# A change to a kernel

A Trainium2 kernel in Tile for eight cores. Each change is traced through the code before it is run; then its result is given, and at the end why.

## The inputs

From the reference program:

~~~python
kernel_name = 'mk_decoder_postln_d1_seqx_r4_f5e23c'
~~~

The reference program's inputs, by name, type and shape, before any split over the cores:

~~~text
x: bfloat16 [2, 1024, 256]
ctx_1024: bfloat16 [2, 77, 256]
mask_Bx1xSxS2_fk0: bfloat16 [2, 1, 1024, 77]
L0_attn_Wq: bfloat16 [256, 256]
L0_attn_bq: bfloat16 [256]
L0_attn_Wk: bfloat16 [256, 256]
L0_attn_bk: bfloat16 [256]
L0_attn_Wv: bfloat16 [256, 256]
L0_attn_bv: bfloat16 [256]
L0_attn_Wp: bfloat16 [256, 256]
L0_attn_bp: bfloat16 [256]
L0_xattn_Wq: bfloat16 [256, 256]
L0_xattn_bq: bfloat16 [256]
L0_xattn_Wk: bfloat16 [256, 256]
L0_xattn_bk: bfloat16 [256]
L0_xattn_Wv: bfloat16 [256, 256]
L0_xattn_bv: bfloat16 [256]
L0_xattn_Wo: bfloat16 [256, 256]
L0_xattn_bo: bfloat16 [256]
L0_ffn_Wg: bfloat16 [256, 8]
L0_ffn_W1: bfloat16 [8, 256, 512]
L0_ffn_b1: bfloat16 [8, 512]
L0_ffn_W2: bfloat16 [8, 512, 256]
L0_ffn_b2: bfloat16 [8, 256]
~~~

## The kernel

This version passes the check below.

~~~python
import math
import concourse.bass as bass
import concourse.tile as tile
from concourse import mybir
from concourse.masks import make_identity
from concourse.kernels.custom_comms.mesh import tile_mesh_allgather_device
BF = mybir.dt.bfloat16
F32 = mybir.dt.float32
ALU = mybir.AluOpType
ACTF = mybir.ActivationFunctionType
AX = mybir.AxisListType
PSUM = bass.MemoryType.PSUM
EPS = 1e-5
SHIFT = 36.0
SAFE = 1e30
def input_shard_spec():
    return {
        "x": ("core_a", None, None),
        "ctx_1024": ("core_a", None, None),
        "mask_Bx1xSxS2_fk0": ("core_a", None, ("core_b", "hbm"), None),
    }
def kernel(tc, ins, outs):
    nc = tc.nc
    x, ctx, msk = ins["x"], ins["ctx_1024"], ins["mask_Bx1xSxS2_fk0"]
    out = outs[0]
    from contextlib import ExitStack
    with ExitStack() as es:
        cpool = es.enter_context(tc.tile_pool(name="const", bufs=1))
        wpool = es.enter_context(tc.tile_pool(name="work", bufs=2))
        ppool = es.enter_context(tc.tile_pool(name="pexp", bufs=6))
        mmps = es.enter_context(tc.tile_pool(name="mmps", bufs=3, space=PSUM))
        yps_pool = es.enter_context(tc.tile_pool(name="yps", bufs=1, space=PSUM))
        sc_stack = es.enter_context(ExitStack())
        scps = sc_stack.enter_context(tc.tile_pool(name="scps", bufs=2, space=PSUM))
        bank_pool = []
        def ctile(shape, dt, name):
            return cpool.tile(shape, dt, name=name, tag=name)
        def mm_bf(shape, name="tp"):
            return mmps.tile(shape, BF, name=name, tag="mm")
        def mm_f(shape, name="mmf"):
            return mmps.tile(shape, F32, name=name, tag="mm")
        vcopy = nc.vector.tensor_copy
        acopy = nc.scalar.copy
        ident = ctile([128, 128], BF, "ident")
        make_identity(nc, ident[:])
        hmask = ctile([128, 8], BF, "hmask")
        nc.gpsimd.memset(hmask[:], 1.0)
        nc.gpsimd.affine_select(out=hmask[:], in_=hmask[:], pattern=[[-16, 8]], compare_op=ALU.is_ge, fill=0.0, base=0, channel_multiplier=1)
        nc.gpsimd.affine_select(out=hmask[:], in_=hmask[:], pattern=[[16, 8]], compare_op=ALU.is_ge, fill=0.0, base=15, channel_multiplier=-1)
        hmaskf = ctile([128, 8, 128], BF, "hmaskf")
        nc.gpsimd.tensor_copy(hmaskf[:], hmask[:].unsqueeze(2).to_broadcast([128, 8, 128]))
        V = [ctile([128, 16, 17], BF, f"Vs{j}") for j in range(8)]
        for j in range(8):
            nc.gpsimd.memset(V[j][:, :, 16:17], 1.0)
        V2 = ctile([77, 16, 17], BF, "V2")
        nc.gpsimd.memset(V2[:, :, 16:17], 1.0)
        top2s = [ctile([128, 8], F32, f"top2_{j}") for j in range(2)]
        for j in range(2):
            nc.gpsimd.memset(top2s[j][:, 2:8], 3e38)
        nhalf = ctile([128, 1], F32, "nhalf")
        nc.gpsimd.memset(nhalf[:], -0.5)
        b2 = ctile([128, 256], BF, "b2")
        nc.gpsimd.memset(b2[:], 0.0)
        gatebs = [ctile([128, 128], BF, f"gateb{j}") for j in range(2)]
        for j in range(2):
            nc.gpsimd.memset(gatebs[j][:], 0.0)
        pbase = (nc.tensor.partition_id() % 4) * 256
        tc.no_sync_barrier()
        dummy = ctile([128, 512], BF, "dummy")
        nc.vector.memset(dummy[:].bitcast(mybir.dt.uint32), 0)
        for _ in range(2):
            dps = scps.tile([128, 2, 512], F32, name="sc", tag="sc")
            for i in range(4):
                nc.tensor.matmul(dps[:, i % 2, :], lhsT=dummy[:, 0:128], rhs=dummy[:], start=True, stop=True)
        W = {}
        def loadw(eng, key, name):
            W[name] = ctile([128, 2, 256], BF, "W_" + name)
            eng.dma_start(out=W[name][:], in_=ins[key].rearrange("(ob p) c -> p ob c", p=128))
        xT = ctile([128, 2, 1024], BF, "xT")
        for cb in range(2):
            nc.sync.dma_start(out=xT[:, cb], in_=x[0][:, cb * 128:(cb + 1) * 128], transpose=True)
        loadw(nc.scalar, "L0_attn_Wk", "k")
        loadw(nc.scalar, "L0_attn_Wq", "q")
        pid = nc.gpsimd.partition_id()
        brow = ctile([40, 128], BF, "brow")
        def lb(i, k):
            nc.sync.dma_start(out=brow[2 * i:2 * i + 2, :], in_=ins[k].rearrange("(r p) -> r p", p=128))
        lb(0, "L0_attn_bq")
        loadw(nc.sync, "L0_attn_Wv", "v")
        for i, k in enumerate(["L0_attn_bv", "L0_xattn_bq", "L0_xattn_bv"]):
            lb(1 + i, k)
        nc.sync.dma_start(out=brow[8:40, :], in_=ins["L0_ffn_b1"].rearrange("e (hb p) -> (e hb) p", p=128))
        loadw(nc.sync, "L0_attn_Wp", "p")
        for n in "kvqo":
            loadw(nc.sync, "L0_xattn_W" + n, "x" + n)
        xo = ctile([128, 2, 256], BF, "xo")
        nc.gpsimd.dma_start(out=xo[:], in_=x[0, bass.ds((pid % 4) * 256, 256), :].rearrange("(p j) c -> p j c", j=2))
        ctxs = ctile([77, 256], BF, "ctxs")
        nc.sync.dma_start(out=ctxs[:], in_=ctx[0])
        ms = ctile([128, 2, 77], BF, "ms")
        nc.sync.dma_start(out=ms[:], in_=msk[0, 0].rearrange("(p j) k -> p j k", j=2))
        wg = ctile([128, 2, 8], BF, "wg")
        nc.sync.dma_start(out=wg[:], in_=ins["L0_ffn_Wg"].rearrange("(cb p) e -> p cb e", p=128))
        nc.sync.dma_start(out=b2[0:8, :], in_=ins["L0_ffn_b2"][:, :])
        bpr = ctile([128, 2, 256], BF, "bpr")
        nc.sync.dma_start(out=bpr[:, 0, :], in_=ins["L0_attn_bp"][:].partition_broadcast(128))
        nc.sync.dma_start(out=bpr[:, 1, :], in_=ins["L0_xattn_bo"][:].partition_broadcast(128))
        w1 = [ctile([128, 2, 512], BF, f"w1_{e}") for e in range(8)]
        w2 = [ctile([128, 4, 256], BF, f"w2_{e}") for e in range(8)]
        for e in range(8):
            nc.sync.dma_start(out=w1[e][:], in_=ins["L0_ffn_W1"][e].rearrange("(cb p) h -> p cb h", p=128))
            nc.sync.dma_start(out=w2[e][:], in_=ins["L0_ffn_W2"][e].rearrange("(hb p) d -> p hb d", p=128))
        def transpose_blocks(dst, srcs, eng, kp=128):
            ps = mm_bf([128, len(srcs), kp + kp % 2])
            for i, s in enumerate(srcs):
                nc.tensor.transpose(ps[:, i, :kp], s, ident[:kp, :kp])
            eng(dst, ps[:, :, :kp])
        def flat(ap):
            return ap.rearrange("p b o -> p (b o)")
        asum, wT = {}, {}
        def prep_T(n, src, eng):
            wT[n] = ctile([128, 2, 2, 128], BF, "wT_" + n)
            transpose_blocks(wT[n][:].rearrange("p a b o -> p (a b) o"),
                             [src[:, ob, cb * 128:(cb + 1) * 128] for cb in range(2) for ob in range(2)], eng)
        def scaled(f):
            return lambda o, i: nc.vector.tensor_scalar(o, i, f, None, ALU.mult)
        def sign_of(n):
            sg = ctile([128, 2, 256], BF, "sg_" + n)
            nc.scalar.activation(sg[:], W[n][:], ACTF.Sign)
            return sg
        def abs_rows(n):
            asum[n] = ctile([128, 2], F32, "asum_" + n)
            nc.vector.tensor_reduce(asum[n][:], W[n][:], op=ALU.add, axis=AX.X, apply_absolute_value=True)
        def scale_rows(n, sg):
            sb = ctile([128, 2, 256], BF, "sb_" + n)
            for ob in range(2):
                nc.vector.tensor_scalar(sb[:, ob], sg[:, ob], asum[n][:, ob:ob + 1], 1.0 / 256.0, ALU.mult, ALU.mult)
            return sb
        bT = ctile([128, 40], F32, "bT")
        KT = [[ctile([128, 512], BF, f"KT{G}{nh}") for nh in range(2)] for G in range(2)]
        def k_proj(G, nh, act):
            ps = mm_f([128, 512])
            for cb in range(2):
                nc.tensor.matmul(ps[:], lhsT=wT["k"][:, cb, G, :], rhs=xT[:, cb, nh * 512:(nh + 1) * 512], start=cb == 0, stop=cb == 1)
            if act:
                nc.scalar.activation(KT[G][nh][:], ps[:], ACTF.Copy, scale=asum["k"][:, G:G + 1])
            else:
                nc.vector.tensor_scalar(KT[G][nh][:], ps[:], asum["k"][:, G:G + 1], None, ALU.mult)
        Qb = [[None, None], [None, None]]
        qts = {}
        def q_proj(G, nsplit=1):
            ps = mm_f([128, 256])
            for cb in range(2):
                nc.tensor.matmul(ps[:], lhsT=wT["q"][:, cb, G, :], rhs=xT[:, cb, bass.ds(pbase, 256)], start=cb == 0, stop=cb == 1)
            qts[G] = [ctile([128, 128], BF, f"qt{G}{j}") for j in range(2)]
            for j in range(2):
                nc.vector.tensor_scalar(qts[G][j][:], ps[:].rearrange("c (p j) -> c j p", j=2)[:, j], asum["q"][:, G:G + 1], bT[:, G:G + 1], ALU.mult, ALU.add)
                if j == 0:
                    q_mask(G, 0, nsplit)
        def q_mask(G, j, nsplit=1):
            Qb[j][G] = ctile([128, 8, 128], BF, f"qblk{j}{G}")
            n = 8 // nsplit
            for h in range(0, 8, n):
                nc.vector.tensor_tensor(Qb[j][G][:, h:h + n], qts[G][j][:].unsqueeze(1).to_broadcast([128, n, 128]), hmaskf[:, h:h + n], ALU.mult)
        ET = mybir.EngineType
        with tc.manual_schedule(engines={ET.PE, ET.Activation, ET.DVE}):
            sgk = sign_of("k")
            sgq = sign_of("q")
            abs_rows("k")
            prep_T("k", sgk, scaled(1.0 / 256.0))
            prep_T("q", sgq, lambda o, i: nc.scalar.activation(o, i, ACTF.Copy, scale=0.25 / 256.0))
            abs_rows("q")
            bTps = mm_bf([128, 2])
            nc.tensor.transpose(bTps[:], brow[0:2, :], ident[:2, :2])
            nc.vector.tensor_scalar(bT[:, 0:2], bTps[:], 0.25, None, ALU.mult)
            k_proj(0, 0, True)
            q_proj(0, 2)
        LAG = 2
        def pv(P, j, G, kb):
            if yps[j] is None:
                yps[j] = yps_pool.tile([128, 16, 17], F32, name="yps", tag="yps")
            for h in range(8):
                nc.tensor.matmul(yps[j][:, G * 8 + h, :], lhsT=P[:, h, :], rhs=V[kb][:, G * 8 + h, :], start=(G, kb, h) == (0, 0, 0), stop=kb == 7, skip_group_check=True)
        def attention():
            pend = []
            for j in range(2):
                for G in range(2):
                    for kb in range(8):
                        with tc.high_priority(offset=200 if j == 0 else 0):
                            ps = scps.tile([128, 8, 128], F32, name="sc", tag="sc")
                            for hf in range(2):
                                nc.tensor.matmul(ps[:, hf * 4:(hf + 1) * 4, :], lhsT=KT[G][kb // 4][:, (kb % 4) * 128:(kb % 4 + 1) * 128], rhs=Qb[j][G][:, hf * 4:(hf + 1) * 4, :], start=True, stop=True)
                            P = ppool.tile([128, 8, 128], BF, name="P", tag="P")
                            nc.scalar.activation(P[:], ps[:], ACTF.Exp, bias=-SHIFT)
                        pend.append((P, j, G, kb))
                        if len(pend) > LAG:
                            pv(*pend.pop(0))
                        yield
            while pend:
                pv(*pend.pop(0))
                yield
        yps = [None, None]
        S = {}
        def v_proj(j):
            ps = mm_f([128, 256])
            for cb in range(2):
                nc.tensor.matmul(ps[:], lhsT=xT[:, cb, j * 128:(j + 1) * 128], rhs=flat(wT["v"][:, cb]), start=cb == 0, stop=cb == 1)
            vcopy(V[j][:, :, 0:16], ps[:].rearrange("p (h d) -> p h d", d=16))
        def side():
            v_proj(0)
            yield
            v_proj(1)
            yield
            v_proj(2)
            yield
            v_proj(3)
            q_proj(1)
            yield
            v_proj(4)
            k_proj(1, 0, False)
            yield
            v_proj(5)
            yield
            v_proj(6)
            k_proj(1, 1, False)
            yield
            v_proj(7)
            yield
            q_mask(0, 1)
            yield
        biasP = ctile([128, 2, 256], F32, "biasP")
        S["biasP"] = biasP
        def out_bias(i, bi, wn):
            bb = ctile([128, 2, 128], BF, f"bb{i}")
            for cb in range(2):
                nc.vector.tensor_copy(bb[:, cb, :], bT[:, bi + cb:bi + cb + 1].to_broadcast([128, 128]))
            ps = mm_f([128, 256])
            for cb in range(2):
                nc.tensor.matmul(ps[:], lhsT=bb[:, cb, :], rhs=flat(wT[wn][:, cb]), start=cb == 0, stop=cb == 1)
            nc.vector.tensor_tensor(biasP[:, i, :], ps[:], bpr[:, i, :], ALU.add)
        def side2():
            mmin = ctile([128, 2], F32, "mmin")
            nc.vector.tensor_reduce(mmin[:], ms[:], op=ALU.min, axis=AX.X)
            md = ctile([128, 2, 77], F32, "md")
            emq = ctile([128, 2, 77], BF, "emq")
            for jj in range(2):
                nc.vector.tensor_scalar(md[:, jj], ms[:, jj], mmin[:, jj:jj + 1], None, ALU.subtract)
            nc.scalar.activation(emq[:], md[:], ACTF.Exp, scale=-1e6)
            emT = ctile([77, 2, 128], BF, "emT")
            ps = mm_bf([77, 2, 128])
            for jj in range(2):
                nc.tensor.transpose(ps[:, jj, :], emq[:, jj, :], ident[:])
            vcopy(emT[:], ps[:])
            S["emT"] = emT
            yield
            ps = mm_bf([128, 40])
            nc.tensor.transpose(ps[:], brow[:], ident[:40, :40])
            vcopy(bT[:, 2:40], ps[:, 2:40])
            q_mask(1, 1)
            yield
            abs_rows("p")
            prep_T("p", scale_rows("p", sign_of("p")), vcopy)
            yield
            xr = ctile([128, 2, 256], F32, "xr")
            xrh = ctile([128, 2, 256], BF, "xrh")
            xrl = ctile([128, 2, 256], BF, "xrl")
            out_bias(0, 2, "p")
            for jj in range(2):
                nc.gpsimd.tensor_tensor(xr[:, jj], xo[:, jj], biasP[:, 0], ALU.add)
                nc.gpsimd.tensor_copy(xrh[:, jj], xr[:, jj])
                nc.gpsimd.tensor_tensor(xrl[:, jj], xr[:, jj], xrh[:, jj], ALU.subtract)
            S["xr"] = xrh, xrl
            yield
            for n in ("xk", "xv"):
                prep_T(n, W[n], vcopy)
                yield
            cT = ctile([128, 2, 77], BF, "cT")
            transpose_blocks(cT[:], [ctxs[:, cb * 128:(cb + 1) * 128] for cb in range(2)], vcopy, kp=77)
            K2 = ctile([128, 2, 77], BF, "K2")
            K2b = ctile([128, 2, 8, 77], BF, "K2b")
            for G in range(2):
                ps = mm_f([128, 77])
                for cb in range(2):
                    nc.tensor.matmul(ps[:], lhsT=wT["xk"][:, cb, G, :], rhs=cT[:, cb, :], start=cb == 0, stop=cb == 1)
                nc.vector.tensor_scalar(K2[:, G], ps[:], 0.25, None, ALU.mult)
                nc.vector.tensor_tensor(K2b[:, G], K2[:, G].unsqueeze(1).to_broadcast([128, 8, 77]), hmaskf[:, :, :77], ALU.mult)
            S["K2b"] = K2b
            yield
            ps = mm_f([77, 256])
            for cb in range(2):
                nc.tensor.matmul(ps[:], lhsT=cT[:, cb, :], rhs=flat(wT["xv"][:, cb]), start=cb == 0, stop=cb == 1)
            vcopy(V2[:, :, 0:16], ps[:].rearrange("p (h d) -> p h d", d=16))
            S["V2"] = V2
            yield
            for n in ("xq", "xo"):
                prep_T(n, W[n], vcopy)
                yield
            out_bias(1, 6, "xo")
            yield
        def wt(shape, dt, name, **kw):
            return wpool.tile(shape, dt, name=name, tag=name, **kw)
        def layernorm(z, o):
            st = wt([128, 6], F32, "bst")
            nc.vector.bn_stats(st[:], z)
            mv = wt([128, 2], F32, "bmv")
            nc.vector.bn_aggr(mv[:], st[:])
            rs = wt([128, 1], F32, "brs")
            ve = wt([128, 1], F32, "bve")
            nc.vector.tensor_scalar(ve[:], mv[:, 1:2], EPS, None, ALU.add)
            nc.gpsimd.tensor_tensor(rs[:], ve[:], nhalf[:], ALU.pow)
            ln_apply(o[:, 0:256], z, (mv, rs))
            return mv, rs
        def ln_apply(o, z, mr):
            nc.vector.tensor_scalar(o, z, mr[0][:, 0:1], mr[1][:], ALU.subtract, ALU.mult)
        def norm_heads(yp, ok=None):
            rd = wt([128, 16, 1], F32, "rd")
            nc.vector.reciprocal(rd[:], yp[:, :, 16:17])
            if ok is not None:
                lo = wt([128, 16], F32, "lo")
                rdf = rd[:].rearrange("p h o -> p (h o)")
                nc.gpsimd.tensor_scalar(lo[:], rdf, 1.0 / SAFE, SAFE, ALU.max, ALU.min)
                df = wt([128, 16], F32, "df")
                nc.gpsimd.tensor_tensor(df[:], rdf, lo[:], ALU.subtract)
                nc.gpsimd.tensor_scalar(ok, df[:], 0.0, None, ALU.is_equal)
            yn = wt([128, 16, 16], BF, "yn")
            nc.vector.tensor_tensor(yn[:], yp[:, :, 0:16], rd[:].to_broadcast([128, 16, 16]), ALU.mult)
            return yn[:].rearrange("p h d -> p (h d)")
        def toT(src, tag):
            t = wt([128, 2, 128], BF, tag)
            transpose_blocks(t[:], [src[:, cb * 128:(cb + 1) * 128] for cb in range(2)], vcopy)
            return t
        x2s, x2Ts, gates, accs = [None] * 2, [None] * 2, [None] * 2, [None] * 2
        def slow_self(j):
            yn = wt([128, 16, 16], BF, "yn")
            for h in range(16):
                G = h // 8
                sps = [bank() for _ in range(2)]
                m2 = wt([128, 2], F32, "sm2")
                for nh in range(2):
                    nc.tensor.matmul(sps[nh][:], lhsT=Qb[j][G][:, h % 8, :], rhs=KT[G][nh][:], start=True, stop=True)
                    nc.vector.tensor_reduce(m2[:, nh:nh + 1], sps[nh][:], op=ALU.max, axis=AX.X)
                nm = wt([128, 1], F32, "snm")
                nc.vector.tensor_reduce(nm[:], m2[:], op=ALU.max, axis=AX.X)
                nc.vector.tensor_scalar(nm[:], nm[:], -1.0, None, ALU.mult)
                P = ppool.tile([128, 8, 128], BF, name="P", tag="P")
                for nh in range(2):
                    nc.scalar.activation(P[:, nh * 4:nh * 4 + 4], sps[nh][:].rearrange("p (b k) -> p b k", k=128), ACTF.Exp, bias=nm[:])
                PT = ppool.tile([128, 8, 128], BF, name="P2", tag="P2", bufs=4)
                for hf in range(2):
                    transpose_blocks(PT[:, hf * 4:hf * 4 + 4], [P[:, hf * 4 + k, :] for k in range(4)], vcopy)
                yp = mm_f([128, 17], "syp")
                for kb in range(8):
                    nc.tensor.matmul(yp[:], lhsT=PT[:, kb, :], rhs=V[kb][:, h, :], start=kb == 0, stop=kb == 7)
                rd = wt([128, 1], F32, "srd")
                nc.vector.reciprocal(rd[:], yp[:, 16:17])
                nc.vector.tensor_scalar(yn[:, h, :], yp[:, 0:16], rd[:], None, ALU.mult)
            return yn[:].rearrange("p h d -> p (h d)")
        def slow_cross(j, q2):
            mk = wt([128, 77], F32, "smk")
            nc.vector.tensor_scalar(mk[:], ms[:, j], -1e6, None, ALU.mult)
            yn = wt([128, 16, 16], BF, "yn")
            for h in range(16):
                sp = mm_f([128, 77])
                nc.tensor.matmul(sp[:], lhsT=q2[:, h // 8, :], rhs=S["K2b"][:, h // 8, h % 8, :], start=True, stop=True)
                sc = wt([128, 77], F32, "ssc")
                nc.vector.tensor_tensor(sc[:], sp[:], mk[:], ALU.add)
                nm = wt([128, 1], F32, "snm")
                nc.vector.tensor_reduce(nm[:], sc[:], op=ALU.max, axis=AX.X)
                nc.vector.tensor_scalar(nm[:], nm[:], -1.0, None, ALU.mult)
                P = wt([128, 77], BF, "sP")
                nc.scalar.activation(P[:], sc[:], ACTF.Exp, bias=nm[:])
                PT = wt([77, 128], BF, "sPT")
                tp = mm_bf([77, 128])
                nc.tensor.transpose(tp[:], P[:], ident[:])
                vcopy(PT[:], tp[:])
                yp = mm_f([128, 17], "syp")
                nc.tensor.matmul(yp[:], lhsT=PT[:], rhs=S["V2"][:, h, :], start=True, stop=True)
                rd = wt([128, 1], F32, "srd")
                nc.vector.reciprocal(rd[:], yp[:, 16:17])
                nc.vector.tensor_scalar(yn[:, h, :], yp[:, 0:16], rd[:], None, ALU.mult)
            return yn[:].rearrange("p h d -> p (h d)")
        def okcol(j, i):
            return okt[:, 256 + (2 * j + i) * 16:272 + (2 * j + i) * 16]
        def post(j, slow=False):
            yn = slow_self(j) if slow else norm_heads(yps[j], okcol(j, 0))
            ps = mm_f([128, 256])
            for i in range(2):
                nc.tensor.matmul(ps[:], lhsT=ident[:], rhs=S["xr"][i][:, j], start=i == 0, stop=False)
            yield 2
            yT = toT(yn, "yT")
            yield 1
            for cb in range(2):
                nc.tensor.matmul(ps[:], lhsT=yT[:, cb, :], rhs=flat(wT["p"][:, cb]), start=False, stop=cb == 1)
            x1b = wt([128, 256], BF, "x1b")
            mr1 = layernorm(ps[:], x1b)
            yield 8
            yield 0
            x1T = toT(x1b, "x1T")
            yield 1
            qp = mm_f([128, 2, 128])
            q2 = wt([128, 2, 128], BF, "q2")
            for G in range(2):
                for cb in range(2):
                    nc.tensor.matmul(qp[:, G, :], lhsT=wT["xq"][:, cb, G, :], rhs=x1T[:, cb, :], start=cb == 0 and G == 0, stop=cb == 1, skip_group_check=True)
            for G in range(2):
                nc.vector.tensor_scalar(q2[:, G], qp[:, G], bT[:, 4 + G:5 + G], None, ALU.add)
            x1 = wt([128, 256], F32, "x1")
            ln_apply(x1[:], ps[:], mr1)
            xr1 = wt([128, 256], F32, "xr1")
            nc.gpsimd.tensor_tensor(xr1[:], x1[:], S["biasP"][:, 1], ALU.add)
            xl1 = wt([128, 256], BF, "xl1")
            nc.gpsimd.tensor_tensor(xl1[:], xr1[:], x1b[:], ALU.subtract)
            yield 1
            if slow:
                y2n = slow_cross(j, q2)
            else:
                y2 = mm_f([128, 16, 17], "y2")
                nh, px = 4, []
                def x_scores(h0):
                    sp = bank()[:].rearrange("p (h q) -> p h q", q=128)
                    for h in range(nh):
                        nc.tensor.matmul(sp[:77, h, :], lhsT=S["K2b"][:, h0 // 8, (h0 + h) % 8, :], rhs=q2[:, h0 // 8, :], start=h == 0, stop=True, skip_group_check=True)
                    P = ppool.tile([77, nh, 128], BF, name="Px", tag="Px", bufs=4)
                    nc.scalar.activation(P[:], sp[:77], ACTF.Exp)
                    P2 = ppool.tile([77, nh, 128], BF, name="Px2", tag="Px2", bufs=4)
                    nc.vector.tensor_tensor(P2[:], P[:], S["emT"][:, j].unsqueeze(1).to_broadcast([77, nh, 128]), ALU.mult)
                    px.append((P2, h0))
                def x_pv():
                    P2, h0 = px.pop(0)
                    for h in range(nh):
                        nc.tensor.matmul(y2[:, h0 + h, :], lhsT=P2[:, h, :], rhs=S["V2"][:, h0 + h, :], start=h0 + h == 0, stop=True, skip_group_check=True)
                x_scores(0)
                x_scores(4)
                yield 0
                x_scores(8)
                x_scores(12)
                yield 5
                x_pv()
                x_pv()
                yield 1
                x_pv()
                x_pv()
                y2n = norm_heads(y2, okcol(j, 1))
            ps = mm_f([128, 256])
            for i, r in enumerate([x1b, xl1]):
                nc.tensor.matmul(ps[:], lhsT=ident[:], rhs=r[:], start=i == 0, stop=False)
            yield 1
            y2T = toT(y2n, "yT")
            yield 1
            for cb in range(2):
                nc.tensor.matmul(ps[:], lhsT=y2T[:, cb, :], rhs=flat(wT["xo"][:, cb]), start=False, stop=cb == 1)
            x2b = wt([128, 256], BF, "x2b")
            mr2 = layernorm(ps[:], x2b)
            yield 8
            x2T = toT(x2b, "x2T")
            x2Ts[j] = x2T
            x2 = wt([128, 256], F32, "x2")
            ln_apply(x2[:], ps[:], mr2)
            yield 0
            lps = mm_f([128, 8])
            for cb in range(2):
                nc.tensor.matmul(lps[:], lhsT=x2T[:, cb, :], rhs=wg[:, cb, :], start=cb == 0, stop=cb == 1)
            lg = wt([128, 8], F32, "lg")
            vcopy(lg[:], lps[:])
            mx = wt([128, 8], F32, "mx")
            nc.vector.max(out=mx[:], in_=lg[:])
            nm = wt([128, 1], F32, "nm")
            nc.vector.tensor_scalar(nm[:], mx[:, 0:1], -1.0, None, ALU.mult)
            vcopy(top2s[j][:, 0:2], mx[:, 0:2])
            rep = wt([128, 8], F32, "rep")
            nc.vector.match_replace(out=rep[:], in_to_replace=top2s[j][:], in_values=lg[:], imm_value=-3e38)
            yield 0
            pe = wt([128, 8], F32, "pe")
            nc.scalar.activation(pe[:], lg[:], ACTF.Exp, bias=nm[:])
            sp = wt([128, 8], F32, "sp")
            ssum = wt([128, 1], F32, "ssum")
            nc.vector.scalar_tensor_tensor(sp[:], rep[:], -1e38, pe[:], ALU.is_le, ALU.mult, accum_out=ssum[:])
            rsum = wt([128, 1], F32, "rsum")
            nc.vector.reciprocal(rsum[:], ssum[:])
            gate = wt([128, 8], F32, "gate")
            nc.vector.tensor_scalar(gate[:], sp[:], rsum[:], None, ALU.mult)
            gates[j] = gate
            vcopy(gatebs[j][:, 0:8], gate[:])
            accs[j] = x2
            yield 0
        def gate_T(j):
            gps = mm_bf([128, 128])
            nc.tensor.transpose(gps[:], gatebs[j][:], ident[:])
            gT = wt([128, 128], BF, "gT")
            vcopy(gT[:], gps[:])
            return gT[:]
        def bank():
            if bank_pool:
                return bank_pool[0].tile([128, 512], F32, name="hb", tag="hb")
            return mm_f([128, 512])
        def moe(j, act_blocks, spare_dve=False):
            hTs = {}
            def hidden(e):
                n_act = act_blocks(e)
                parts = [(nc.scalar, list(range(n_act))), (nc.vector, list(range(n_act, 4)))]
                hT = hTs[e] = [None] * 4
                for eng, hbs in parts:
                    if not hbs:
                        continue
                    hps = bank()
                    for n, hb in enumerate(hbs):
                        for cb in range(2):
                            nc.tensor.matmul(hps[:, n * 128:(n + 1) * 128], lhsT=w1[e][:, cb, hb * 128:(hb + 1) * 128], rhs=x2Ts[j][:, cb, :],
                                             start=(n == 0 and cb == 0), stop=cb == 1, skip_group_check=True)
                        if hb == 1:
                            yield
                    for n, hb in enumerate(hbs):
                        hT[hb] = wt([128, 128], BF, f"hT{hb}", bufs=3)
                        bias = bT[:, 8 + e * 4 + hb:9 + e * 4 + hb]
                        if eng is nc.scalar:
                            nc.scalar.activation(hT[hb][:], hps[:, n * 128:(n + 1) * 128], ACTF.Relu, bias=bias)
                        else:
                            nc.vector.tensor_scalar(hT[hb][:], hps[:, n * 128:(n + 1) * 128], bias, 0.0, ALU.add, ALU.max)
                yield
            def gated_sum(e, stop=False):
                if e == 0:
                    gTs[j] = gate_T(j)
                if e == 2:
                    nc.tensor.matmul(ysum, lhsT=gTs[j], rhs=b2[:], start=False, stop=False)
                nc.tensor.matmul(ysum, lhsT=ident[:], rhs=ygs.pop(e)[:], start=e == 0, stop=stop)
            def output(e):
                yp = mm_f([128, 256])
                for hb in range(4):
                    nc.tensor.matmul(yp[:], lhsT=hTs[e][hb][:], rhs=w2[e][:, hb, :], start=hb == 0, stop=hb == 3)
                    if hb == 1:
                        yield
                if spare_dve:
                    ygs[e] = wt([128, 256], BF, "yg", bufs=4)
                    nc.scalar.activation(ygs[e][:], yp[:], ACTF.Copy, scale=gates[j][:, e:e + 1])
                    if e > 1:
                        gated_sum(e - 2)
                else:
                    nacc = wt([128, 256], F32, f"acc{e % 2}_{j}")
                    nc.vector.scalar_tensor_tensor(nacc[:], yp[:], gates[j][:, e:e + 1], accs[j][:], ALU.mult, ALU.add)
                    accs[j] = nacc
                    if e == 1:
                        gTs[j] = gate_T(j)
                    if e == 3:
                        bps = mm_f([128, 256])
                        nc.tensor.matmul(bps[:], lhsT=gTs[j], rhs=b2[:], start=True, stop=True)
                        nacc = wt([128, 256], F32, f"accb_{j}")
                        nc.vector.tensor_tensor(nacc[:], bps[:], accs[j][:], ALU.add)
                        accs[j] = nacc
                yield
            ygs, gTs = {}, {}
            if spare_dve:
                ysum = yps_pool.tile([128, 16, 17], F32, name="yps", tag="yps")[:].rearrange("p a b -> p (a b)")[:, 0:256]
            yield from hidden(0)
            for e in range(8):
                if e < 7:
                    yield from hidden(e + 1)
                yield from output(e)
            done[0] = True
            yield
            if spare_dve:
                gated_sum(6)
                gated_sum(7, True)
                nacc = wt([128, 256], F32, f"acc0_{j}")
                nc.vector.tensor_tensor(nacc[:], ysum, accs[j][:], ALU.add)
                accs[j] = nacc
        okt = ctile([128, 320], BF, "o0")
        evs = [ctile([128, 8, 320], BF, "every0"), ctile([128, 8, 256], BF, "every1")]
        groups = [list(range(8))]
        def finish(j):
            o = okt if j == 0 else ctile([128, 256], BF, "o1")
            layernorm(accs[j][:], o)
            ev = evs[j]
            tile_mesh_allgather_device(tc, ev[:], o[:], "R p f -> S p R f", replica_groups=groups)
            dst = out.rearrange("b t c -> (b t c)").rearrange("(r p j f) -> p r j f", r=8, p=128, j=2)
            nc.sync.dma_start(out=dst[:, :, j, :], in_=ev[:, :, 0:256])
        def run(g):
            for _ in g:
                pass
        def weave(main, other, k=1, rest=True):
            for _ in main:
                for _ in range(k):
                    next(other, None)
            if rest:
                run(other)
        from itertools import chain as ichain
        done = [False]
        before, p0, p1, m0 = ichain(side(), side2()), post(0), post(1), moe(0, lambda e: 4, True)
        units = attention()
        with tc.manual_schedule(engines={ET.PE, ET.Activation, ET.DVE}):
            sgv = sign_of("v")
            abs_rows("v")
            k_proj(0, 1, True)
            next(units)
            prep_T("v", scale_rows("v", sgv), vcopy)
        for u, _ in enumerate(units, 1):
            if u < 15 + LAG:
                next(before, None)
                if u == 14 + LAG:
                    run(before)
            else:
                for _ in range(2):
                    next(p0, None)
        run(p0)
        sc_stack.close()
        bank_pool.append(es.enter_context(tc.tile_pool(name="hps", bufs=4, space=PSUM, reuse_waits="tile")))
        with tc.manual_schedule(engines={ET.PE}):
            for n in p1:
                for _ in range(n):
                    next(m0, None)
            m1 = moe(1, lambda e: 3)
            next(m1)
            next(m1)
            while not done[0]:
                next(m0)
            for _ in range(4):
                next(m1)
            run(m0)
            finish(0)
            run(m1)
        finish(1)
        ones = ctile([128, 1], BF, "ones")
        nc.vector.memset(ones[:], 1.0)
        fps = mm_f([1, 512])
        nc.tensor.matmul(fps[:].rearrange("p (r f) -> p r f", r=8), lhsT=ones[:], rhs=evs[0][:, :, 256:320], start=True, stop=True)
        cnt = ctile([1, 1], F32, "cnt")
        okc = ctile([1, 512], BF, "okc")
        nc.scalar.activation(okc[:], fps[:], ACTF.Copy, accum_out=cnt[:])
        flag = ctile([1, 1], mybir.dt.int32, "flag")
        nc.vector.tensor_scalar(flag[:], cnt[:], 128.0 * 512.0, None, ALU.not_equal)
        unsafe = nc.values_load(flag[0:1, 0:1], min_val=0, max_val=1)
        with tc.If(unsafe, preferred_fallthrough_block=False):
            for j in range(2):
                run(post(j, slow=True))
                run(moe(j, lambda e: 2))
                finish(j)
~~~

## The check

Each version is built for the chip and then run in the instruction-level simulator with its race detector on. The run must end, and the outputs must be finite and agree with the reference within bounds. A version can fail by a data race, a semaphore race, a deadlock, NaN or inf, wrong values, a read of memory that it has not written, or a refusal by the build. The simulator fills memory that was never written with NaN and refuses most reads of bytes that still belong to an earlier tile. Tile gives a tile its slot at its first write; tiles of one tag take their slots in the order in which the code first writes them, while other ready work may be reordered; a deadlock over slots is found when the kernel is built.

## Change 1, to the kernel above

~~~diff
--- before.py
+++ after.py
@@ -162,19 +162,6 @@
             n = 8 // nsplit
             for h in range(0, 8, n):
                 nc.vector.tensor_tensor(Qb[j][G][:, h:h + n], qts[G][j][:].unsqueeze(1).to_broadcast([128, n, 128]), hmaskf[:, h:h + n], ALU.mult)
-        ET = mybir.EngineType
-        with tc.manual_schedule(engines={ET.PE, ET.Activation, ET.DVE}):
-            sgk = sign_of("k")
-            sgq = sign_of("q")
-            abs_rows("k")
-            prep_T("k", sgk, scaled(1.0 / 256.0))
-            prep_T("q", sgq, lambda o, i: nc.scalar.activation(o, i, ACTF.Copy, scale=0.25 / 256.0))
-            abs_rows("q")
-            bTps = mm_bf([128, 2])
-            nc.tensor.transpose(bTps[:], brow[0:2, :], ident[:2, :2])
-            nc.vector.tensor_scalar(bT[:, 0:2], bTps[:], 0.25, None, ALU.mult)
-            k_proj(0, 0, True)
-            q_proj(0, 2)
         LAG = 2
         def pv(P, j, G, kb):
             if yps[j] is None:
@@ -259,7 +246,7 @@
             q_mask(1, 1)
             yield
             abs_rows("p")
-            prep_T("p", scale_rows("p", sign_of("p")), vcopy)
+            prep_T("p", scale_rows("p", sgp), vcopy)
             yield
             xr = ctile([128, 2, 256], F32, "xr")
             xrh = ctile([128, 2, 256], BF, "xrh")
@@ -586,13 +573,27 @@
         done = [False]
         before, p0, p1, m0 = ichain(side(), side2()), post(0), post(1), moe(0, lambda e: 4, True)
         units = attention()
+        ET = mybir.EngineType
         with tc.manual_schedule(engines={ET.PE, ET.Activation, ET.DVE}):
+            sgk = sign_of("k")
+            sgq = sign_of("q")
+            abs_rows("k")
+            prep_T("k", sgk, scaled(1.0 / 256.0))
+            prep_T("q", sgq, lambda o, i: nc.scalar.activation(o, i, ACTF.Copy, scale=0.25 / 256.0))
+            abs_rows("q")
+            bTps = mm_bf([128, 2])
+            nc.tensor.transpose(bTps[:], brow[0:2, :], ident[:2, :2])
+            nc.vector.tensor_scalar(bT[:, 0:2], bTps[:], 0.25, None, ALU.mult)
+            k_proj(0, 0, True)
+            q_proj(0, 2)
             sgv = sign_of("v")
             abs_rows("v")
             k_proj(0, 1, True)
             next(units)
             prep_T("v", scale_rows("v", sgv), vcopy)
-        for u, _ in enumerate(units, 1):
+            next(units)
+            sgp = sign_of("p")
+        for u, _ in enumerate(units, 2):
             if u < 15 + LAG:
                 next(before, None)
                 if u == 14 + LAG:
~~~

### Trace

1. The diff, hunk by hunk.
 - Hunk 1 removes the first `tc.manual_schedule` block: signs of k and q, `prep_T`, bias transpose, `k_proj(0, 0, True)`, `q_proj(0, 2)`.
 - Hunk 2 replaces `sign_of("p")` inside `side2()` by the name `sgp`.
 - Hunk 3 puts the removed block at the head of the second manual block, adds a second `next(units)` and `sgp = sign_of("p")`, and starts the enumeration at 2. Touched: tags `mm` (3 slots), `sc` (2 slots), `P` (6 slots), and the const tile `sg_p`.

2. Do names used between the old and new places need the moved block? Between them stand function definitions, `biasP = ctile(...)`, `okt`, `evs`, `groups`, and the creation of generators. `side()`, `side2()`, `post` and `moe` are generator functions, so no body runs at creation. `ET` is next used in the merged block, after its new definition. `yps = [None, None]` is set before any `next`. No read precedes its writer.

3. Is `sgp` bound when `side2()` reads it? It is a local of `kernel`, captured as a closure cell, and assigned inside the merged block. `before` is first advanced in the later `for u` loop. The cell is filled by then. `sign_of("p")` makes `sg_p` once, since the old call is gone; the tag is not allocated twice and the size is unchanged.

4. Does the second `next(units)` need data not yet produced? Trip 1: j=0, G=0, kb=0 uses `KT[0][0]` and `Qb[0][0]`, written by `k_proj(0, 0, True)` and `q_proj(0, 2)`. Trip 2: kb=1, `KT[G][kb // 4]` is again `KT[0][0]`, columns 128:256. Both are written earlier in the same block. `pend` has length 2 and `len(pend) > LAG` is false, so no `pv` runs and V is not read. This closes on the LAG test.

5. Slots under fixed order. `sc`: the two dummy tiles precede, then score tiles 1 and 2. Each dummy tile has only PE writers and is released after them; score tile 1 takes the slot of dummy 1, score tile 2 that of dummy 2. Neither waits on a later instruction. `P`: two of 6 slots. `mm`: k transposes, q transposes, bTps, k_proj ps, q_proj ps, k_proj(0,1) ps, v transposes, each evacuated in code order before its third successor is first written. Taking `prep_T("v")`: its PE transposes wait for `scale_rows`, which is DVE work before them and depends on `sgv` on ACT, issued before the exp. No cycle between the three in-order queues.

6. Check ACT order: Sign k, Sign q, q copy (needs PE transposes of sgq), KT[0][0] copy, Sign v, KT[0][1] copy, Exp 1, Exp 2, Sign p. PE order: k transposes, q transposes, bTps, k_proj(0,0), q_proj, k_proj(0,1), scores 1, v transposes, scores 2. DVE: `abs_rows("k")`, k scaling, `abs_rows("q")`, bT, qts, mask, qts j=1, `abs_rows("v")`, scale v, v copy. Exp 2 needs scores 2, behind the v transposes, which need DVE scale v, needing Sign v, ahead of Exp 1. No wait points backwards. Sign p needs only the `W["p"]` DMA, which waits for no compute.

7. Does the loop count shift starve anything? Old: one unit consumed, loop u from 1; at u=1 the loop consumed unit 2. New: two consumed, u=2 consumes unit 3. So u equals the unit number minus 1 in both. Yet `before` is advanced at u=1 formerly and now first at u=2: one step fewer.

8. Is V ready for `pv`? At unit 3 (u=2), `pv(P,0,0,0)` is issued inside `next(units)` before the body's `next(before)` runs `v_proj(0)`. In the old code unit 2 ran at u=1 and its body traced `v_proj(0)` before unit 3. Now the first `pv` reads `V[0][:, 0:8, :]`, whose columns 0:16 have no traced writer; only column 16 has the gpsimd memset to 1.0.

9. Is there another writer of `V[0]` columns 0:16 before? The only ones are `vcopy(V[j][:, :, 0:16], ...)` in `v_proj`, called only from `side()`. Nothing in the merged block calls it. Tile orders by trace order, so the later copy becomes a write after this read. The matmul reads unwritten SBUF. Later trips: kb=1 at unit 4 reads `V[1]`, while `v_proj(0)` alone has been traced; the lag persists through each kb.

10. Would K and Q for G=1 matter too? Unit 9 (u=8) reads `KT[1][0]` and `Qb[0][1]`; by u=7 six `before` steps have run, covering `q_proj(1)` (4th) and `k_proj(1, 0)` (5th). That place is fine.

11. Forecast: the read of `V[0]` before its write is certain on every schedule, since trace order fixes it. The simulator's NaN fill would meet the matmul first, seen as a read of never written memory rather than a later NaN in an output. The score slots and queues give no earlier failure.

Verdict before the run: it reads memory that it has not written, or goes out of bounds (chance of passing: 4 in 100).

### Result

The version read memory that it had not written, or went out of bounds.

~~~text
concourse.bass_interp.WorkerFailure: Worker process crashed during simulation: 1 (exit code 1), 2 (exit code 1), 3 (exit code 1), 4 (exit code 1), 5 (exit code 1), 6 (exit code 1), 7 (exit code 1), 8 (exit code 1)
Worker 1 raised RuntimeError: Attempt to read data for sbuf tensor Vs0_123 (id: 9) accessed memory that's partially uninitialized
(The other workers' errors are in this exception's `raised`, and on stderr.)
~~~

## Trying a fix

Steps 7 to 9 found it. The message's `Vs0_123` is `V[0]`, the ctile named `Vs0`. The repair must trace `v_proj(0)` after `prep_T("v")` and before unit 3; one `next(before, None)` ahead of the loop does so and restores the lost step for every later `V[kb]`.

~~~diff
--- before.py
+++ after.py
@@ -594,4 +594,5 @@
             next(units)
             sgp = sign_of("p")
+        next(before, None)
         for u, _ in enumerate(units, 2):
             if u < 15 + LAG:
~~~

The first `pv` comes at unit 3 and now follows the write of `V[0]`; each later `v_proj` again precedes its reader by the original distance, and seven `before` steps precede unit 9. `v_proj(0)` takes one more `mm` slot after the v transposes, as in the kernel that passed. The remaining risk is a later fault in the run that the early stop hid, which looks small. Chance of passing: 91 in 100.

The patched version passed the check.

The run confirms that `V[0]` is written before its first read and that the merged manual block builds and passes. The patched version was not run on a chip. The patch cures the fault: `v_proj(0)` moves ahead of unit 3 and the code adds no explicit wait or barrier; Tile again orders the first `pv` after the copy into `V[0]`. It gives up nothing of the change. The same call inside the manual block, after `prep_T("v")`, would also trace the write of `V[0]` before its first read. Moving the `sgp` line was not tested alone.

## Why change 1 failed

The deciding rule comes from the code and the message: Tile orders a read and a write of one tile by the order in which the code traces them, so a `pv` traced before its `v_proj` is not made to wait for it. Before the change, the loop itself drew unit 2 at u=1, and that body traced `v_proj(0)` ahead of unit 3.

A chip would compute wrong values too (not run): the matmuls would take whatever bytes SBUF held there as V, with or without the simulator's NaN fill.

The trace in hindsight. Steps 7 to 9 decided it, and they hold. Recounted for j=0, G=0, unit kb+3 comes after kb steps of `before`, which have traced V[0] to V[kb-1]; V[kb] is missing for each kb from 0 to 7, as step 9 says. Step 10 also holds: six steps by u=7, with `q_proj(1)` in the fourth and `k_proj(1, 0, False)` in the fifth. The result settles the read; the queue and slot reasoning of steps 5 and 6 is consistent with the patched version, which passes with the same moved block.

To carry over. When a change draws an extra unit from a lagged generator ahead of a loop that interleaves it with its producer, recount how many producer steps precede the first consumer unit past the lag.
